# A change to a kernel

A Trainium2 kernel in raw Bass. Each change is traced through the code before it is run; then its result is given, and at the end why.

## The inputs

From the reference program:

~~~python
kernel_name = 'mk_xattn_seq_d2_seqx_r4_96f1b7'
~~~

The reference program's inputs, by name, type and shape:

~~~text
x: float32 [8, 256, 256]
ctx_1024: float32 [8, 256, 256]
L0_xattn_mmha_wq: float32 [256, 256]
L0_xattn_mmha_wq_b: float32 [256]
L0_xattn_mmha_wk: float32 [256, 256]
L0_xattn_mmha_wk_b: float32 [256]
L0_xattn_mmha_wv: float32 [256, 256]
L0_xattn_mmha_wv_b: float32 [256]
L0_xattn_mmha_wo: float32 [256, 256]
L0_xattn_mmha_wo_b: float32 [256]
L0_xattn_mha_wq: float32 [256, 256]
L0_xattn_mha_wq_b: float32 [256]
L0_xattn_mha_wk: float32 [256, 256]
L0_xattn_mha_wk_b: float32 [256]
L0_xattn_mha_wv: float32 [256, 256]
L0_xattn_mha_wv_b: float32 [256]
L0_xattn_mha_wo: float32 [256, 256]
L0_xattn_mha_wo_b: float32 [256]
L0_xattn_ln1_g: float32 [256]
L0_xattn_ln1_b: float32 [256]
L0_xattn_ln2_g: float32 [256]
L0_xattn_ln2_b: float32 [256]
L0_xattn_ln3_g: float32 [256]
L0_xattn_ln3_b: float32 [256]
L0_xattn_ffn_w1: float32 [256, 1024]
L0_xattn_ffn_b1: float32 [1024]
L0_xattn_ffn_w2: float32 [1024, 256]
L0_xattn_ffn_b2: float32 [256]
L1_xattn_sa_wq: float32 [256, 256]
L1_xattn_sa_bq: float32 [256]
L1_xattn_sa_wk: float32 [256, 256]
L1_xattn_sa_bk: float32 [256]
L1_xattn_sa_wv: float32 [256, 256]
L1_xattn_sa_bv: float32 [256]
L1_xattn_sa_wo: float32 [256, 256]
L1_xattn_sa_bo: float32 [256]
L1_xattn_ca_wq: float32 [256, 256]
L1_xattn_ca_bq: float32 [256]
L1_xattn_ca_wk: float32 [256, 256]
L1_xattn_ca_bk: float32 [256]
L1_xattn_ca_wv: float32 [256, 256]
L1_xattn_ca_bv: float32 [256]
L1_xattn_ca_wo: float32 [256, 256]
L1_xattn_ca_bo: float32 [256]
L1_xattn_ln1_g: float32 [256]
L1_xattn_ln1_b: float32 [256]
L1_xattn_ln2_g: float32 [256]
L1_xattn_ln2_b: float32 [256]
L1_xattn_ln3_g: float32 [256]
L1_xattn_ln3_b: float32 [256]
L1_xattn_router_w: float32 [256, 8]
L1_xattn_router_b: float32 [8]
L1_xattn_e_w1: float32 [8, 256, 1024]
L1_xattn_e_b1: float32 [8, 1024]
L1_xattn_e_w2: float32 [8, 1024, 256]
L1_xattn_e_b2: float32 [8, 256]
~~~

## The kernel

This version passes the check below. Parts that the changes do not touch are left out, as marked.

~~~python
from contextlib import ExitStack
import numpy as np
import concourse.bass as bass
from concourse import mybir
F32 = mybir.dt.float32
F32R = mybir.dt.float32r
BF16 = mybir.dt.bfloat16
U32 = mybir.dt.uint32
I32 = mybir.dt.int32
ALU = mybir.AluOpType
ACT = mybir.ActivationFunctionType
AX_X = mybir.AxisListType.X
P = 128
B, S, D = 8, 256, 256
H, DK = 16, 16
FF, E = 1024, 8
TILES = S // P
KC = D // P
FC = FF // P
HPC = H // KC
LANES = 4
TURNS = B // LANES
CALLS = 4
NCALL = CALLS * LANES
ALL_TILES = B * TILES
# ... lines 26 to 28 left out
GROUP = 256
GT = GROUP // P
TOP = 2
REGION = 2 * B * S
EXPERT_TILES = REGION // GROUP
SLOT_TILES = (TOP * B * S + E * (GROUP - 1)) // GROUP
assert SLOT_TILES % 2 == 1
# ... lines 36 to 42 stand in the diff
       "vector": {"max": 0.5, "q": 1.7, "k": 1.7, "wo": 1.2, "down": 2, "turn": 0.5, "out": 0.6, "ln": 1.3, "apply": 3, "router": 0.5},
       "gpsimd": {"T": 1, "ln": 1.4},
       "sync": {"ctx": 2, "q": 2, "k": 2, "shift": 1, "store": 1}}
MAX_PACE = 0.75
CAUSAL = (True, False, True, False)
def plan_slot(s):
    steps = []
    if 0 <= s - 3 < NCALL:
        c, lane = divmod(s - 3, LANES)
        steps += [(0.9, "weigh", lane, (c, 3)), (1.3, "out", lane, (c, 1)), (2.5, "turn", lane, c), (3.5, "out_T", lane, c), (5, "wo", lane, c)]
        if c == 1:
            steps += [(5.5, "ln", lane, FFN), (5.5, "apply", lane, FFN), (9.2, "T", lane, FFN)]
            steps += [(10.2 + j, "up", lane, j) for j in range(FC // 2)]
            steps += [(14.4, "down", lane, FFN)]
# ... lines 57 to 64 stand in the diff
        steps += [(25, "free", lane, "late") for lane in (2, 3)]
        steps += [(0, "load", lane, "early") for lane in (0, 1)]
    if s < NCALL:
        c, lane = divmod(s, LANES)
        if c == 0:
            steps += [(1, "ctx", lane, 0)]
        if s == 0:
            steps += [(0, "ln", lane, c), (0, "apply", lane, c)]
        steps += [(1.5, "T", lane, c), (4, "q", lane, c), (6.5, "k", lane, c), (9, "v", lane, c)]
    if s + 1 < NCALL and (s + 1) // LANES != 2:
        c, lane = divmod(s + 1, LANES)
        steps += [(5.5, "ln", lane, c), (5.5, "apply", lane, c)]
    if 0 <= s - 1 < NCALL:
        c, lane = divmod(s - 1, LANES)
        steps += [(MAX_PACE * h, "max", lane, (c, h)) for h in range(H)]
        steps += [(MAX_PACE * H + 1.4, "shift", lane, c)]
    if 0 <= s - 2 < NCALL:
        c, lane = divmod(s - 2, LANES)
        steps += [(h + 0.1, "head", lane, (c, h)) for h in range(H)]
        steps += [(4 * g + 5.6, "weigh", lane, (c, g)) for g in range(3)]
        steps += [(10.7, "out", lane, (c, 0))]
    return [(s * H + at, kind, lane, arg) for at, kind, lane, arg in steps]
STEPS = sorted((step for s in range(NCALL + 3) for step in plan_slot(s)), key=lambda step: step[0])
def count_steps():
    place, total = {}, {}
    for _, kind, lane, arg in STEPS:
# ... lines 91 to 96 left out
USES = {"ctx": 1, "T": 1, "q": 1, "k": 1, "v": 1, "shift": 1, "turn": 2, "out_T": 1, "wo": 1, "up": 1, "down": 1, "final_T": 1, "router": 1, "rank": 1}
def count_work():
    uses, n = {}, 0
    for _, kind, lane, arg in STEPS:
# ... lines 101 to 104 left out
WORK, WORK_TOTAL, WORK_PER_BANK = count_work()
def build(nc, t, out):
    with ExitStack() as ctx:
        def sb(name, shape, dt=F32):
            return ctx.enter_context(nc.sbuf_tensor(name, shape, dt))
        x_rows = nc.dram_tensor("x_rows", [B, S, D], F32).ap()
        slots_x = nc.dram_tensor("slots_x", [X_TILES * GROUP, D], F32).ap()
        ident = sb("ident", [P, P])
        minus_half = sb("minus_half", [P, TILES])
        eps = sb("eps", [P, TILES])
        top = sb("top", [P, ALL_TILES, E])
# ... lines 116 to 125 stand in the diff
        def ring(n, name, shape, dt=F32):
            return [sb(f"{name}{i}", shape, dt) for i in range(n)]
        def psum(name):
            return ctx.enter_context(nc.psum_tensor(name, [P, 512], F32))
        def sem(name):
            return ctx.enter_context(nc.semaphore(name))
        wq = [sb(f"wq{c}", [P, KC, D]) for c in range(CALLS)]
        wk = [sb(f"wk{c}", [P, KC, D]) for c in range(CALLS)]
        wv = [sb(f"wv{c}", [P, KC, D]) for c in range(CALLS)]
        wo = [sb(f"wo{c}", [P, KC, D]) for c in range(CALLS)]
        w1 = sb("w1", [P, KC, FF])
        w2 = sb("w2", [P, FC, D])
# ... lines 138 to 141 left out
        bo = sb("bo", [P, CALLS, D])
        b2 = sb("b2", [P, D])
# ... lines 144 to 146 left out
        post = {3: "L1_xattn_ln1", FINAL: "L1_xattn_ln2"}
        gain = {k: sb(f"gain_{k}", [P, D]) for k in post}
        shift = {k: sb(f"shift_{k}", [P, D]) for k in post}
# ... lines 150 to 152 left out
        x = ring(LANES, "x", [P, TILES, D])
        cT = ring(LANES, "cT", [P, KC, S])
# ... lines 155 to 157 left out
        ctx_in = ring(2, "ctx_in", [P, TILES, D])
        h = ring(2, "h", [P, TILES, D])
# ... lines 160 to 165 left out
        before = sb("before", [P, P], BF16)
# ... lines 167 to 170 left out
        index_f = sb("index_f", [P, TILES, TOP])
        chosen = [sb(f"chosen{i}", [P, TILES, E]) for i in range(TOP)]
        both = sb("both", [P, TILES * E], BF16)
# ... lines 174 to 180 stand in the diff
        probs = ring(8, "probs", [P, TILES * S])
        inv_sum = sb("inv_sum", [P, TILES, H])
        o = sb("o", [P, TILES, D])
# ... lines 184 to 189 left out
        centred = sb("centred", [P, TILES, D])
# ... lines 191 to 202 left out
        x_in = [sem(f"x_in{i}") for i in range(LANES)]
# ... lines 204 to 228 left out
        x_ready = sem("x_ready")
        hidden_ready = sem("hidden_ready")
        final_T_ready = sem("final_T_ready")
# ... lines 232 to 241 stand in the diff
            return it * TOTAL[kind] + PLACE[kind, lane, arg] + 1
        def filled(it, kind, lane, arg, j=0):
            return it * WORK_TOTAL + WORK[kind, lane, arg, j][0] + 1
        def bank(kind, lane, arg, j=0):
            return work[WORK[kind, lane, arg, j][1]]
        def freed(kind, lane, arg, j=0):
            return work_free[WORK[kind, lane, arg, j][1]]
        def bank_uses(it, kind, lane, arg, j=0):
            _, b, k = WORK[kind, lane, arg, j]
# ... lines 251 to 253 left out
        def run(it, step, lag):
            own = [(at + lag.get(kind, 0), kind, lane, arg) for at, kind, lane, arg in STEPS if kind in step]
            for _, kind, lane, arg in sorted(own, key=lambda one: one[0]):
                step[kind](it, lane, arg)
# ... lines 258 to 262 left out
        SCATTER = 16 * TOP * TILES
# ... lines 264 to 270 left out
        def _(sp):
# ... lines 272 to 288 left out
            sp.dma_start(slots_x[E * REGION:E * REGION + GROUP, :].rearrange("(g p) d -> p g d", p=P), zeros[:].unsqueeze(1).to_broadcast([P, GT, D])).then_inc(zeroed, 16)
            def stack_q(it, lane, c):
                buf = (c * LANES + lane) % 3
                sp.wait_ge(q_hi_ready, nth(it, "q", lane, c))
                for half in range(KC):
                    for row in (0, 2 * DK):
                        at = half * 64 + row
                        sp.dma_start(q_stack[buf][at:at + DK].bitcast(F32), q_hi[:, half, :].bitcast(F32)).then_inc(stacked[buf], 16)
                rows = q_stack[buf][3 * DK:3 * DK + 65:64].bitcast(F32)
                sp.dma_start(rows, zeros[0:2].unsqueeze(1).to_broadcast([2, HPC, S])).then_inc(stacked[buf], 16)
                sp.wait_ge(q_lo_ready, nth(it, "q", lane, c))
                for half in range(KC):
                    at = half * 64 + DK
                    sp.dma_start(q_stack[buf][at:at + DK].bitcast(F32), q_lo[:, half, :].bitcast(F32)).then_inc(stacked[buf], 16)
            def stack_k(it, lane, c):
                buf = (c * LANES + lane) % 3
                sp.wait_ge(k_hi_ready, nth(it, "k", lane, c))
                for half in range(KC):
                    for row in (0, DK):
                        at = half * 64 + row
                        sp.dma_start(k_stack[buf][at:at + DK].bitcast(F32), k_hi[:, half, :].bitcast(F32)).then_inc(stacked[buf], 16)
                sp.wait_ge(k_lo_ready, nth(it, "k", lane, c))
                for half in range(KC):
                    at = half * 64 + 2 * DK
                    sp.dma_start(k_stack[buf][at:at + DK].bitcast(F32), k_lo[:, half, :].bitcast(F32)).then_inc(stacked[buf], 16)
            def stack_shift(it, lane, c):
                sp.wait_ge(shift_T_ready, nth(it, "shift", lane, c))
# ... lines 316 to 318 left out
            def next_context(it, lane, _):
                sp.wait_ge(ctx_T_ready, nth(it, "ctx", lane, 0))
# ... lines 321 to 324 left out
            def store(it, lane, _):
                sp.wait_ge(work_full, filled(it, "final_T", lane, FINAL))
                sp.dma_start(rows_of(x_rows, it, lane), x[lane][:]).then_inc(stored, 16)
            def load(it, lane, when):
                if when == "late":
                    sp.wait_ge(x_free[lane - 2], it + FREE_AT_FIRST)
                    load_x(it, lane)
                else:
                    sp.wait_ge(scattered[lane], SCATTER * (it + 1))
# ... lines 334 to 337 left out
            for lane in (0, 1):
                sp.wait_ge(x_in[lane], 16 * (TURNS + 1))
            for lane in range(LANES):
                sp.wait_ge(scattered[lane], SCATTER * TURNS)
            for i in range(2):
                sp.wait_ge(ctx_loaded[i], 16 * (2 * TURNS + 1))
        @block.gpsimd
        def _(pool):
# ... lines 346 to 354 left out
            pool.iota(next_slot[:], pattern=[[REGION, E]], base=0, channel_multiplier=0, allow_small_or_imprecise_dtypes=True)
# ... lines 356 to 360 left out
            for m in (ident, ident_b):
# ... lines 362 to 366 left out
            pool.sem_inc(consts, 1)
            def inverse_root(it, lane, stage):
                pool.wait_ge(var_ready, nth(it, "ln", lane, stage))
                pool.tensor_tensor(var_eps[:], mean_var[:, :, 1], eps[:], ALU.add)
                pool.drain()
                pool.tensor_tensor(rstd[:], var_eps[:], minus_half[:], ALU.pow).then_inc(rstd_ready, 1)
            pool.wait_ge(loaded_rows, 16 * FIRST_ROWS)
            def add_bias(it, lane, stage):
                if stage == 1 and lane == 0:
                    pool.wait_ge(loaded_rest, 16 * REST_ROWS)
                pool.wait_ge(work_full, filled(it, "T", lane, stage))
# ... lines 378 to 385 stand in the diff
                    for j in range(TOP):
                        pool.indirect_dma_start(slots_x, bass.IndirectOffsetOnAxis(ap=slots[lane][:, j, i:i + 1], axis=0), x[lane][:, i, :], None).then_inc(scattered[lane], 16)
            def free_x(it, lane, _):
                pool.wait_ge(scattered[lane], SCATTER * (it + 1))
                pool.sem_inc(x_free[lane - 2], 1)
            with pool.Fori(0, TURNS) as it:
                run(it, {"ln": inverse_root, "T": add_bias, "scatter": scatter, "free": free_x}, LAG["gpsimd"])
        @block.tensor
        def _(pe):
# ... lines 395 to 401 stand in the diff
                return bank(kind, lane, arg, j)
            def transpose_rows(dst, src):
                for k in range(KC):
                    for i in range(TILES):
                        last = pe.transpose(dst[:, k * S + i * P:k * S + (i + 1) * P], src[:, i, k * P:(k + 1) * P], ident[:])
                return last
            def ctx_T(it, lane, _):
                pe.wait_ge(ctx_loaded[lane % 2], 16 * (it * 2 + lane // 2 + 1))
                transpose_rows(take(it, "ctx", lane, 0), ctx_in[lane % 2]).then_inc(work_full, 1)
# ... lines 411 to 428 left out
            def project_k(it, lane, c):
                if not CAUSAL[c]:
                    pe.wait_ge(ctx_T_ready, nth(it, "ctx", lane, 0))
# ... lines 432 to 455 left out
            def shift_T(it, lane, c):
# ... lines 457 to 478 left out
            def weigh_values(it, lane, arg):
                c, g = arg
                n = c * LANES + lane
                dst, at = pv[g // 2], (g % 2) * S
# ... lines 483 to 494 left out
            def turn(it, lane, c):
                n = c * LANES + lane
                for i in range(2):
                    pe.wait_ge(u_ready[i], call(it, n) + 1 + FREE_AT_FIRST)
                for qt in range(TILES):
                    dst = take(it, "turn", lane, c, qt)
                    for g in range(H // 4):
                        last = pe.transpose(dst[:, g * P:(g + 1) * P], u[n % 2][:, g, qt * P:(qt + 1) * P], ident[:])
                    last.then_inc(work_full, 1)
            def out_T(it, lane, c):
                pe.wait_ge(o_ready, nth(it, "turn", lane, c))
                transpose_rows(take(it, "out_T", lane, c), o).then_inc(work_full, 1)
            def out_project(it, lane, c):
                pe.wait_ge(oT_ready, nth(it, "out_T", lane, c))
                project_rows(it, "wo", lane, c, wo[c], oT, KC)
            def final_T(it, lane, stage):
                pe.wait_ge(h_ready, nth(it, "ln", lane, stage))
                transpose_rows(take(it, "final_T", lane, stage), x[lane]).then_inc(work_full, 1)
            def router(it, lane, stage):
                pe.wait_ge(final_T_ready, nth(it, "final_T", lane, stage))
# ... lines 515 to 524 left out
            def up(it, lane, j):
# ... lines 526 to 534 left out
            def down(it, lane, _):
                pe.wait_ge(hidden_ready, nth(it, "up", lane, FC // 2 - 1))
# ... lines 537 to 542 left out
        def _(act):
# ... lines 544 to 561 left out
            for k, name in post.items():
                act.dma_start(gain[k][:], t[name + "_g"].partition_broadcast(P)).then_inc(loaded_rest, 16)
                act.dma_start(shift[k][:], t[name + "_b"].partition_broadcast(P)).then_inc(loaded_rest, 16)
# ... lines 565 to 570 left out
            def ctx_T(it, lane, _):
                act.wait_ge(work_full, filled(it, "ctx", lane, 0))
                act.activation(cT[lane][:].rearrange("p k s -> p (k s)"), bank("ctx", lane, 0)[:], ACT.Copy).then_inc(freed("ctx", lane, 0), 1)
                act.drain()
                act.sem_inc(ctx_T_ready, 1)
            def rows_T(it, lane, stage):
# ... lines 577 to 587 left out
                act.sem_inc(hT_ready, 1)
            def final_T(it, lane, stage):
                act.wait_ge(work_full, filled(it, "final_T", lane, stage))
# ... lines 591 to 604 stand in the diff
                    for half in range(KC):
                        last = act.activation(dst[:, half, :], bank(kind, lane, c)[:, half * S:(half + 1) * S], ACT.Identity, bias=bias[:, c, half:half + 1])
                    last.then_inc(ready, 1)
                return step
            def shift_T(it, lane, c):
                act.wait_ge(work_full, filled(it, "shift", lane, c))
                act.activation(neg_max_T[:], bank("shift", lane, c)[0:H, 0:S], ACT.Copy).then_inc(shift_T_ready, 1)
                act.drain()
                act.sem_inc(freed("shift", lane, c), 1)
            def values(it, lane, c):
                act.wait_ge(work_full, filled(it, "v", lane, c))
                act.activation(v[(c * LANES + lane) % 3][:, :, :, 0:DK], bank("v", lane, c)[:].rearrange("p (t h d) -> p t h d", t=TILES, d=DK), ACT.Copy).then_inc(freed("v", lane, c), 1)
                act.drain()
                act.sem_inc(v_ready, 1)
            def out_T(it, lane, c):
                act.wait_ge(work_full, filled(it, "out_T", lane, c))
                for k in range(KC):
                    last = act.activation(oT[:, k, :], bank("out_T", lane, c)[:, k * S:(k + 1) * S], ACT.Identity, bias=bv[:, c, k:k + 1])
                last.then_inc(oT_ready, 1)
                act.drain()
                act.sem_inc(freed("out_T", lane, c), 1)
            def up(it, lane, j):
                act.wait_ge(work_full, filled(it, "up", lane, j))
                for m in range(2):
                    f = 2 * j + m
                    act.activation(hidden[:, f, :], bank("up", lane, j)[:, m * S:(m + 1) * S], ACT.Relu, bias=b1[:, f:f + 1])
                act.drain()
                act.sem_inc(freed("up", lane, j), 1)
                act.sem_inc(hidden_ready, 1)
            def exps(it, lane, arg):
                c, hd = arg
                n = c * LANES + lane
                width = S + P if CAUSAL[c] else TILES * S
                act.wait_ge(s2_full, call(it, n) * H + hd + 1)
                if hd % 4 == 0:
                    act.wait_ge(weighed[hd // 4 % 2], call(it, n) * 2 + hd // 8 + FREE_AT_FIRST)
# ... lines 641 to 647 stand in the diff
                dve.memset(k_stack[i][:].bitcast(F32), 1.0)
                dve.memset(q_stack[i][:].bitcast(F32), 0.0)
            dve.drain()
# ... lines 651 to 661 left out
            def norm(it, lane, stage):
# ... lines 663 to 671 left out
                dve.sem_inc(var_ready, 1)
# ... lines 673 to 686 left out
            def lo_part(kind, hi, dst, bias, hi_ready, ready):
                def step(it, lane, c):
                    if c == 1 and lane == 0:
                        dve.wait_ge(loaded_rest, 16 * REST_ROWS)
                    dve.wait_ge(hi_ready, nth(it, kind, lane, c))
                    for half in range(KC):
                        dve.scalar_tensor_tensor(out=dst[:, half, :], in0=bank(kind, lane, c)[:, half * S:(half + 1) * S], scalar=bias[:, c, half:half + 1],
                                                 in1=hi[:, half, :].bitcast(F32), op0=ALU.add, op1=ALU.subtract)
                    dve.drain()
                    dve.sem_inc(ready, 1)
                    dve.sem_inc(freed(kind, lane, c), 1)
# ... lines 698 to 714 left out
            def normalise(it, lane, c):
                for qt in range(TILES):
                    dve.wait_ge(work_full, filled(it, "turn", lane, c, qt))
# ... lines 718 to 720 left out
                    dve.tensor_tensor(o[:, qt, :].rearrange("p (h d) -> p h d", d=DK), src[:, :, 0:DK],
                                      inv_sum[:, qt, :].unsqueeze(2).to_broadcast([P, H, DK]), ALU.mult).then_inc(freed("turn", lane, c, qt), 1)
                dve.drain()
                dve.sem_inc(o_ready, 1)
            def residual(it, kind, lane, arg, stage):
# ... lines 726 to 729 left out
                dve.sem_inc(freed(kind, lane, arg), 1)
            def choose(it, lane, stage):
                dve.wait_ge(work_full, filled(it, "router", lane, stage))
                src = bank("router", lane, stage)[:, 0:TILES * E].rearrange("p (t e) -> p t e", e=E)
                dve.tensor_tensor(logits[:], src, router_b[:].unsqueeze(1).to_broadcast([P, TILES, E]), ALU.add).then_inc(freed("router", lane, stage), 1)
# ... lines 735 to 740 left out
                dve.tensor_copy(top[:, bass.ds((it * LANES + lane) * TILES, TILES), :], ordered[:])
# ... lines 742 to 745 left out
                for i in range(TOP):
                    dve.tensor_tensor(chosen[i][:], iota_e[:].unsqueeze(1).to_broadcast(wide), index_f[:, :, i:i + 1].to_broadcast(wide), ALU.is_equal)
                dve.drain()
                dve.tensor_tensor(both[:].rearrange("p (t e) -> p t e", e=E), chosen[0][:], chosen[1][:], ALU.add).then_inc(both_ready, 1)
            def give_slots(it, lane, stage):
                dve.wait_ge(work_full, filled(it, "rank", lane, stage))
                src = bank("rank", lane, stage)[:, 0:2 * TILES * E].rearrange("p (w t e) -> p w t e", w=2, e=E)
                for i in range(TILES):
                    dve.tensor_tensor(slot_e[:, i, :], src[:, 0, i, :], next_slot[:], ALU.add)
                    dve.drain()
                    dve.tensor_tensor(next_slot[:], src[:, 1, i, :], next_slot[:], ALU.add)
                    dve.drain()
                dve.sem_inc(freed("rank", lane, stage), 1)
                for i in range(TOP):
                    dve.tensor_tensor(slot_chosen[i][:], chosen[i][:], slot_e[:], ALU.mult)
                dve.drain()
                for i in range(TOP):
# ... lines 763 to 770 stand in the diff
                              "max": row_max, "out": copy_out, "turn": normalise,
                              "wo": lambda it, lane, c: residual(it, "wo", lane, c, c),
                              "down": lambda it, lane, _: residual(it, "down", lane, FFN, FFN),
                          "router": choose, "rank": give_slots}, LAG["vector"])
def count_residuals():
    place, n = {}, 0
    for _, kind, lane, arg in STEPS:
        if kind in ("wo", "down"):
            place[kind, lane, arg] = n
# ... lines 780 to 786 stand in the diff
        def two(name, shape, dt=F32):
            return [sb(f"{name}{i}", shape, dt) for i in range(2)]
        def sem(name):
            return ctx.enter_context(nc.semaphore(name))
        x_all = sb("x_all", [P, ALL_TILES, D])
        b1 = sb("e_b1", [P, E, FC])
        gain = sb("ln3_gain", [P, D])
        shift = sb("ln3_shift", [P, D])
# ... lines 795 to 800 stand in the diff
        past = sb("past", [P, PLACES, E])
        tiles_past = sb("tiles_past", [P, PLACES, E])
        passed = sb("passed", [P, PLACES])
        start = sb("start", [P, PLACES])
        source_f = sb("source_f", [P, PLACES])
        tile_expert = sb("tile_expert", [P, PLACES], I32)
        tile_source = sb("tile_source", [P, PLACES], I32)
# ... lines 808 to 819 left out
        w2 = sb("e_w2", [P, FC, D])
        w1_hi, w1_lo = two("e_w1_hi", [P, KC, FF], F32R), two("e_w1_lo", [P, KC, FF], F32R)
        w2_hi, w2_lo = two("e_w2_hi", [P, FC, D], F32R), two("e_w2_lo", [P, FC, D], F32R)
        b1_e = two("e_b1_", [P, FC])
        b2_e = two("e_b2_", [P, D])
        rows = two("rows", [P, GT, D])
        rows_hi, rows_lo = two("rows_hi", [P, KC, GROUP], F32R), two("rows_lo", [P, KC, GROUP], F32R)
        hidden = sb("e_hidden", [P, FC, GROUP])
        hidden_hi, hidden_lo = two("e_hidden_hi", [P, FC, GROUP], F32R), two("e_hidden_lo", [P, FC, GROUP], F32R)
        result = two("result", [P, GT, D])
        GOT = 4
        got = [sb(f"got{i}", [P, TOP, TILES, D]) for i in range(GOT)]
# ... lines 832 to 835 left out
        centred = sb("centred_e", [P, TILES, D])
        y = two("e_y", [P, TILES, D])
        bank = [ctx.enter_context(nc.psum_tensor(f"moe{i}", [P, 512], F32)) for i in range(8)]
        up_bank, down_bank, turn_bank = bank[0:4], bank[4:6], bank[6:8]
        slots_y = nc.dram_tensor("slots_y", [SLOT_TILES * GROUP, D], F32).ap()
        x_tiles = slots_x.rearrange("(s g p) d -> p (s g) d", p=P, g=GT)
        y_tiles = slots_y.rearrange("(s g p) d -> p (s g) d", p=P, g=GT)
        gate = sem("gate")
# ... lines 844 to 849 stand in the diff
        w1_loaded, w2_loaded = sem("w1_loaded"), sem("w2_loaded")
        b2_loaded = [sem(f"b2_loaded{i}") for i in range(2)]
        rows_loaded = [sem(f"rows_loaded{i}") for i in range(2)]
# ... lines 853 to 855 left out
        w2_lo_ready = sem("w2_lo_ready")
# ... lines 857 to 859 left out
        up_full = sem("up_full")
# ... lines 861 to 864 left out
        down_full = sem("down_full")
# ... lines 866 to 873 left out
        QUARTERS = FC // 2
# ... lines 875 to 877 left out
        def _(sp):
# ... lines 879 to 882 left out
            def expert(s):
                return sp.value_load(tile_expert[0:1, bass.ds(s, 1)], min_val=0, max_val=E - 1)
            def source(s):
                return sp.value_load(tile_source[0:1, bass.ds(s, 1)], min_val=0, max_val=E * EXPERT_TILES)
            def fetch_first(e):
                sp.dma_start(w1[:], w1_rows[:, bass.ds(e * KC, KC), :]).then_inc(w1_loaded, 16)
            def fetch_second(e):
                sp.dma_start(w2[:], w2_rows[:, bass.ds(e * FC, FC), :]).then_inc(w2_loaded, 16)
            def fetch_bias(e, i):
                sp.dma_start(b2_e[i][:].unsqueeze(1), t["L1_xattn_e_b2"][bass.ds(e, 1), :].partition_broadcast(P)).then_inc(b2_loaded[i], 16)
            def fetch_rows(at, i):
                sp.dma_start(rows[i][:], x_tiles[:, bass.ds(at * GT, GT), :]).then_inc(rows_loaded[i], 16)
            def write(s, i):
                sp.wait_ge(result_ready, s + 1)
                sp.dma_start(y_tiles[:, bass.ds(s * GT, GT), :], result[i][:]).then_inc(written[i], 16)
            sp.wait_ge(tiles_known, 1)
            e0, e1 = expert(0), expert(1)
            fetch_first(e0)
# ... lines 901 to 907 stand in the diff
            fetch_first(e1)
            sp.wait_ge(w2_lo_ready, QUARTERS)
            fetch_second(e1)
            fetch_bias(e1, 1)
            sp.dma_start(x_all[:], x_rows.rearrange("b (t p) d -> p (b t) d", p=P)).then_inc(x_loaded, 16)
            sp.dma_start(gain[:], t["L1_xattn_ln3_g"].partition_broadcast(P)).then_inc(small, 16)
            sp.dma_start(shift[:], t["L1_xattn_ln3_b"].partition_broadcast(P)).then_inc(small, 16)
            def step(n, i, e, at):
                sp.wait_ge(rows_T_full, n + 1)
                fetch_rows(at, i)
                sp.wait_ge(w1_lo_ready, (n + 2) * QUARTERS)
# ... lines 919 to 938 stand in the diff
                sp.wait_ge(rows_loaded[i], 16 * (PAIRS + 2 - i))
            out_rows = out.rearrange("b (t p) d -> p (b t) d", p=P)
# ... lines 941 to 946 left out
        def _(pool):
# ... lines 948 to 950 left out
            pool.sem_inc(made, 1)
            def second_high(s, i):
                pool.wait_ge(w2_loaded, 16 * (s + 1))
                pool.sem_inc(gate, 1)
# ... lines 955 to 966 stand in the diff
            def inverse_root(b):
                pool.wait_ge(var_ready, b + 1)
                pool.tensor_tensor(rstd[:], var_eps[:], minus_half[:], ALU.pow).then_inc(rstd_ready, 1)
            for b in range(B):
                if b >= GOT:
                    pool.wait_ge(summed, b - GOT + 1)
                for m in range(TILES):
                    for j in range(TOP):
                        at = j * ALL_TILES + b * TILES + m
                        pool.indirect_dma_start(got[b % GOT][:, j, m, :], None, slots_y, bass.IndirectOffsetOnAxis(ap=result_slot[:, at:at + 1], axis=0)).then_inc(gathered[b], 16)
# ... lines 977 to 980 left out
        def _(pe):
            def turn(n, i, nth):
                pe.wait_ge(rows_loaded[i], 16 * nth)
                for k in range(KC):
                    for m in range(GT):
                        last = pe.transpose(turn_bank[i][:, k * GROUP + m * P:k * GROUP + (m + 1) * P], rows[i][:, m, k * P:(k + 1) * P], ident[:])
                last.then_inc(rows_T_full, 1)
# ... lines 988 to 991 left out
            def up(n, i):
                pe.wait_ge(rows_lo_ready, n + 1)
                for q in range(QUARTERS):
                    pe.wait_ge(w1_lo_ready, n * QUARTERS + q + 1)
                    if not isinstance(n, int):
                        pe.wait_ge(hidden_ready, (n - 1) * QUARTERS + q + 1)
                    for m in range(2):
                        f = 2 * q + m
                        for k in range(KC):
                            last = pair_products(up_bank[q][:, m * GROUP:(m + 1) * GROUP], [w[i][:, k, f * P:(f + 1) * P] for w in (w1_hi, w1_lo)],
                                                 [r[i][:, k, :] for r in (rows_hi, rows_lo)], k == 0, k == KC - 1)
                    last.then_inc(up_full, 1)
            def down(n, i):
                for m in range(GT):
                    for f in range(FC):
                        if m == 0 and f % 2 == 0:
                            pe.wait_ge(w2_lo_ready, n * QUARTERS + f // 2 + 1)
                            pe.wait_ge(hidden_lo_ready, n * QUARTERS + f // 2 + 1)
                        last = pair_products(down_bank[i][:, m * D:(m + 1) * D], [h[i][:, f, m * P:(m + 1) * P] for h in (hidden_hi, hidden_lo)],
                                             [w[i][:, f, :] for w in (w2_hi, w2_lo)], f == 0, f == FC - 1)
# ... lines 1012 to 1022 stand in the diff
        def _(act):
            def first_high(s, i, q):
                if q == 0:
# ... lines 1026 to 1034 stand in the diff
                    if not isinstance(n, int):
                        act.wait_ge(hidden_lo_ready, (n - 1) * QUARTERS + q + 1)
                    act.wait_ge(up_full, n * QUARTERS + q + 1)
                    for m in range(2):
                        f = 2 * q + m
                        last = act.activation(hidden[:, f, :], up_bank[q][:, m * GROUP:(m + 1) * GROUP], ACT.Gelu, bias=b1_e[i][:, f:f + 1])
# ... lines 1041 to 1052 stand in the diff
                    step(j * 2 + 2 - i, i)
        @block.vector
        def _(dve):
# ... lines 1056 to 1061 stand in the diff
            then(dve.tensor_scalar(tiles_i[:], counts[:], float(GROUP - 1), None, ALU.add))
            then(dve.tensor_scalar(tiles_i[:], tiles_i[:], GROUP.bit_length() - 1, None, ALU.logical_shift_right))
            dve.tensor_copy(tiles_f[:], tiles_i[:])
            then(dve.tensor_copy(ends[0][:], tiles_i[:]))
            at = 0
            for step in (1, 2, 4):
                dve.tensor_copy(ends[1 - at][:, 0:step], ends[at][:, 0:step])
                then(dve.tensor_tensor(ends[1 - at][:, step:], ends[at][:, step:], ends[at][:, :-step], ALU.add))
                at = 1 - at
            end = ends[at]
            then(dve.tensor_tensor(past[:], end[:].unsqueeze(1).to_broadcast([P, PLACES, E]), iota_s[:].unsqueeze(2).to_broadcast([P, PLACES, E]), ALU.is_le))
            dve.tensor_tensor(tiles_past[:], past[:], tiles_f[:].unsqueeze(1).to_broadcast([P, PLACES, E]), ALU.mult)
            then(dve.tensor_reduce(passed[:], past[:], AX_X, ALU.add))
            dve.tensor_reduce(start[:], tiles_past[:], AX_X, ALU.add)
            dve.tensor_scalar(tile_expert[:], passed[:], float(E - 1), None, ALU.min)
            then(dve.scalar_tensor_tensor(out=source_f[:], in0=passed[:], scalar=float(EXPERT_TILES), in1=iota_s[:], op0=ALU.mult, op1=ALU.add))
            then(dve.tensor_tensor(source_f[:], source_f[:], start[:], ALU.subtract))
            then(dve.tensor_scalar(tile_source[:], source_f[:], float(E * EXPERT_TILES), None, ALU.min))
            dve.sem_inc(tiles_known, 1)
            def fetch_bias(s, i):
                e = dve.value_load(tile_expert[0:1, bass.ds(s, 1)], min_val=0, max_val=E - 1)
                dve.tensor_copy(b1_e[i][:].unsqueeze(1), b1[:, bass.ds(e, 1), :]).then_inc(b1_ready, 1)
            def first_low(s, i, q):
                dve.wait_ge(w1_hi_ready, s * QUARTERS + q + 1)
                cols = slice(q * 2 * P, (q + 1) * 2 * P)
                dve.tensor_tensor(w1_lo[i][:, :, cols], w1[:, :, cols], w1_hi[i][:, :, cols].bitcast(F32), ALU.subtract).then_inc(w1_lo_ready, 1)
            def second_low(s, i, q):
                dve.wait_ge(w2_hi_ready, s * QUARTERS + q + 1)
                dve.tensor_tensor(w2_lo[i][:, 2 * q:2 * q + 2, :], w2[:, 2 * q:2 * q + 2, :], w2_hi[i][:, 2 * q:2 * q + 2, :].bitcast(F32), ALU.subtract).then_inc(w2_lo_ready, 1)
            def rows_low(n, i):
                dve.wait_ge(rows_hi_ready, n + 1)
                dve.tensor_tensor(rows_lo[i][:].rearrange("p k g -> p (k g)"), turn_bank[i][:], rows_hi[i][:].bitcast(F32).rearrange("p k g -> p (k g)"), ALU.subtract).then_inc(rows_lo_ready, 1)
            def hidden_low(n, i, q):
                dve.wait_ge(hidden_hi_ready, n * QUARTERS + q + 1)
                dve.tensor_tensor(hidden_lo[i][:, 2 * q:2 * q + 2, :], hidden[:, 2 * q:2 * q + 2, :], hidden_hi[i][:, 2 * q:2 * q + 2, :].bitcast(F32), ALU.subtract).then_inc(hidden_lo_ready, 1)
            def add_bias(n, i, nth):
                dve.wait_ge(b2_loaded[i], 16 * nth)
                dve.wait_ge(written[i], 16 * nth)
                dve.wait_ge(down_full, n + 1)
                dve.tensor_tensor(result[i][:], down_bank[i][:].rearrange("p (g d) -> p g d", g=GT), b2_e[i][:].unsqueeze(1).to_broadcast([P, GT, D]), ALU.add).then_inc(result_ready, 1)
            def shares():
                dve.wait_ge(exps, 1)
                then(dve.tensor_reduce(total[:], gap[:], AX_X, ALU.add))
                then(dve.reciprocal(total[:], total[:]))
                then(dve.tensor_tensor(gap[:, :, 0:TOP], gap[:, :, 0:TOP], total[:].unsqueeze(2).to_broadcast([P, ALL_TILES, TOP]), ALU.mult))
                dve.tensor_tensor(ratio[:], gap[:, :, 1], gap[:, :, 0], ALU.subtract).then_inc(gaps, 1)
                dve.wait_ge(exps, 2)
                then(dve.tensor_scalar(total[:], ratio[:], 1.0, None, ALU.add))
                then(dve.reciprocal(share[:, :, 0], total[:]))
                then(dve.tensor_tensor(share[:, :, 1], ratio[:], share[:, :, 0], ALU.mult))
            def result_places():
                dve.tensor_copy(picked_f[:], slot_of[:].rearrange("p j t -> p (j t)"))
                then(dve.tensor_scalar(expert_i[:], slot_of[:].rearrange("p j t -> p (j t)"), REGION.bit_length() - 1, None, ALU.logical_shift_right))
                dve.tensor_copy(expert_f[:], expert_i[:])
                then(dve.tensor_tensor(moved[:], end[:], tiles_f[:], ALU.subtract))
                then(dve.scalar_tensor_tensor(out=moved[:], in0=iota_e[:], scalar=-float(EXPERT_TILES), in1=moved[:], op0=ALU.mult, op1=ALU.add))
                shape = [P, picks, E]
                then(dve.tensor_tensor(is_expert[:], expert_f[:].unsqueeze(2).to_broadcast(shape), iota_e[:].unsqueeze(1).to_broadcast(shape), ALU.is_equal))
                then(dve.tensor_tensor(is_expert[:], is_expert[:], moved[:].unsqueeze(1).to_broadcast(shape), ALU.mult))
                then(dve.tensor_reduce(expert_f[:], is_expert[:], AX_X, ALU.add))
# ... lines 1122 to 1132 stand in the diff
            fetch_bias(0, 0)
# ... lines 1134 to 1152 stand in the diff
            for b in range(B):
                rows_b = range(b * TILES, (b + 1) * TILES)
                dve.wait_ge(gathered[b], 16 * TOP * TILES)
                for j in range(TOP):
# ... lines 1157 to 1160 left out
                    then(last)
                for m in rows_b:
                    last = dve.bn_stats(stats[:, m - b * TILES, :], x_all[:, m, :])
                then(last)
                for m in range(TILES):
                    last = dve.bn_aggr(mean_var[:, m, :], stats[:, m, :])
                then(last)
# ... lines 1168 to 1170 left out
                then(last)
# ... lines 1172 to 1174 left out
                for m in range(TILES):
                    last = dve.scalar_tensor_tensor(out=y[b % 2][:, m, :], in0=centred[:, m, :], scalar=rstd[:, m:m + 1], in1=shift[:], op0=ALU.mult, op1=ALU.add)
# ... lines 1177 to 1192 left out
~~~

## The check

Each version is built for the chip and then run in the instruction-level simulator with its race detector on. The run must end, and the outputs must be finite and agree with the reference within bounds. A version can fail by a data race, a semaphore race, a deadlock, NaN or inf, wrong values, a read of memory that it has not written, or a refusal by the build. The simulator fills memory that was never written with NaN and refuses most reads of bytes that still belong to an earlier tile.

## Change 1, to the kernel above

~~~diff
--- before.py
+++ after.py
@@ -36,7 +36,6 @@
 PAIRS = SLOT_TILES // 2
 PLACES = SLOT_TILES + 2
 X_TILES = E * EXPERT_TILES + 1
-TAILS_AT_FIRST = 16 * E
 WRITTEN_AT_FIRST = 16
 FFN, FINAL = "ffn", "final"
 LAG = {"scalar": {"ctx": 1, "T": 0.5, "q": 1, "k": 1, "v": 1, "out_T": 0.5, "up": 0.7, "head": 0.3, "shift": 0.5, "final_T": 0.5},
@@ -57,8 +56,6 @@
         elif c == CALLS - 1:
             steps += [(5.5, "ln", lane, FINAL), (5.5, "apply", lane, FINAL), (12, "store", lane, FINAL), (12, "final_T", lane, FINAL),
                       (14.4, "router", lane, FINAL), (19, "rank", lane, FINAL), (21, "scatter", lane, FINAL)]
-            if lane == LANES - 1:
-                steps += [(24, "tails", lane, FINAL)]
     if s in (0, 1):
         steps += [(8, "load", s + 2, "late")]
     if s == NCALL + 2:
@@ -116,10 +113,9 @@
         slot_of = sb("slot_of", [P, TOP, ALL_TILES], U32)
         next_slot = sb("next_slot", [P, E])
         zeros = sb("zeros", [P, S])
-        tails_zeroed = ctx.enter_context(nc.semaphore("tails_zeroed"))
-        attention_part(nc, t, x_rows, slots_x, zeros, tails_zeroed, ident, minus_half, eps, top, slot_of, next_slot)
-        moe_part(nc, t, out, x_rows, slots_x, tails_zeroed, ident, minus_half, top, slot_of, next_slot)
-def attention_part(nc, t, x_rows, slots_x, zeros, tails_zeroed, ident, minus_half, eps, top, slot_of, next_slot):
+        attention_part(nc, t, x_rows, slots_x, zeros, ident, minus_half, eps, top, slot_of, next_slot)
+        moe_part(nc, t, out, x_rows, slots_x, zeros, ident, minus_half, top, slot_of, next_slot)
+def attention_part(nc, t, x_rows, slots_x, zeros, ident, minus_half, eps, top, slot_of, next_slot):
     with ExitStack() as ctx:
         def sb(name, shape, dt=F32):
             return ctx.enter_context(nc.sbuf_tensor(name, shape, dt))
@@ -174,7 +170,6 @@
         slot_e = sb("slot_e", [P, TILES, E])
         slot_chosen = [sb(f"slot_chosen{i}", [P, TILES, E]) for i in range(TOP)]
         slot_f = sb("slot_f", [P, TOP, TILES])
-        free_slot = sb("free_slot", [P, E], I32)
         slots = [sb(f"slots{i}", [P, TOP, TILES], U32) for i in range(LANES)]
         neg_max = sb("neg_max", [P, TILES, H])
         neg_max_T = sb("neg_max_T", [H, S], F32R)
@@ -232,10 +227,8 @@
         both_ready = sem("both_ready")
         slots_ready = sem("slots_ready")
         scattered = [sem(f"scattered{i}") for i in range(LANES)]
+        x_free = [sem(f"x_free{i}") for i in range(2)]
         zeroed = sem("zeroed")
-        x_free = [sem(f"x_free{i}") for i in range(2)]
-        counted = sem("counted")
-        tails_gate = sem("tails_gate")
         gate = sem("scatter_gate")
         stored = sem("stored")
         def nth(it, kind, lane, arg):
@@ -378,8 +371,6 @@
                 row = b2[:] if stage == FFN else bo[:, stage, :]
                 pool.tensor_tensor(x[lane][:], x[lane][:], row.unsqueeze(1).to_broadcast([P, TILES, D]), ALU.add).then_inc(x_biased, 1)
             def scatter(it, lane, stage):
-                if lane == 0:
-                    pool.wait_ge(tails_zeroed, 16 * E * it + TAILS_AT_FIRST)
                 pool.wait_ge(slots_ready, nth(it, "rank", lane, stage))
                 pool.sem_inc(gate, 1)
                 for i in range(TILES):
@@ -395,7 +386,6 @@
             for free in (*x_free, *work_free, *s1_free, *u_ready, *weighed):
                 pe.sem_inc(free, FREE_AT_FIRST)
             pe.sem_inc(probs_ready, len(s2))
-            pe.sem_inc(tails_zeroed, TAILS_AT_FIRST)
             pe.wait_ge(consts, 1)
             def take(it, kind, lane, arg, j=0):
                 pe.wait_ge(freed(kind, lane, arg, j), bank_uses(it, kind, lane, arg, j))
@@ -591,14 +581,6 @@
                 act.activation(hT[lane % 2][:].rearrange("p k s -> p (k s)"), bank("final_T", lane, stage)[:], ACT.Copy).then_inc(final_T_ready, 1)
                 act.drain()
                 act.sem_inc(freed("final_T", lane, stage), 1)
-            def tails(it, lane, _):
-                for i in range(LANES):
-                    act.wait_ge(scattered[i], SCATTER * (it + 1))
-                act.wait_ge(counted, it + 1)
-                act.sem_inc(tails_gate, 1)
-                for e in range(E):
-                    at = act.value_load(free_slot[0:1, e:e + 1], min_val=0, max_val=E * REGION - GROUP)
-                    act.dma_start(slots_x[bass.ds(at, GROUP), :].rearrange("(g p) d -> p g d", p=P), zeros[:].unsqueeze(1).to_broadcast([P, GT, D])).then_inc(tails_zeroed, 16)
             def hi_part(kind, dst, bias, ready):
                 def step(it, lane, c):
                     act.wait_ge(work_full, filled(it, kind, lane, c))
@@ -641,7 +623,7 @@
                 act.activation(probs[hd % 8][:, 0:width], s2[hd % 2][:, 0:width], ACT.Exp, scale=SCALE).then_inc(probs_ready, 1)
             with act.Fori(0, TURNS) as it:
                 run(it, {"ctx": ctx_T, "v": values, "T": rows_T, "q": hi_part("q", q_hi, bq, q_hi_ready), "k": hi_part("k", k_hi, bk, k_hi_ready),
-                              "shift": shift_T, "head": exps, "out_T": out_T, "up": up, "final_T": final_T, "tails": tails}, LAG["scalar"])
+                              "shift": shift_T, "head": exps, "out_T": out_T, "up": up, "final_T": final_T}, LAG["scalar"])
         @block.vector
         def _(dve):
             for i in range(2):
@@ -763,8 +745,6 @@
                     dve.tensor_reduce(slot_f[:, i, :], slot_chosen[i][:], AX_X, ALU.add)
                 dve.drain()
                 dve.tensor_copy(slots[lane][:], slot_f[:]).then_inc(slots_ready, 1)
-                if lane == LANES - 1:
-                    dve.tensor_copy(free_slot[:], next_slot[:]).then_inc(counted, 1)
                 dve.tensor_copy(slot_of[:, :, bass.ds((it * LANES + lane) * TILES, TILES)], slot_f[:])
             with dve.Fori(0, TURNS) as it:
                 run(it, {"ln": norm, "apply": apply_norm, "q": lo_part("q", q_hi, q_lo, bq, q_hi_ready, q_lo_ready), "k": lo_part("k", k_hi, k_lo, bk, k_hi_ready, k_lo_ready),
@@ -780,7 +760,7 @@
             n += 1
     return place
 X_PLACE = count_residuals()
-def moe_part(nc, t, out, x_rows, slots_x, tails_zeroed, ident, minus_half, top, slot_of, next_slot):
+def moe_part(nc, t, out, x_rows, slots_x, zeros, ident, minus_half, top, slot_of, next_slot):
     with ExitStack() as ctx:
         def sb(name, shape, dt=F32):
             return ctx.enter_context(nc.sbuf_tensor(name, shape, dt))
@@ -795,6 +775,7 @@
         iota_e = sb("iota_e", [P, E])
         iota_s = sb("iota_s", [P, PLACES])
         counts = sb("counts", [P, E])
+        free_slot = sb("free_slot", [P, E], I32)
         tiles_i = sb("tiles_i", [P, E], I32)
         tiles_f = sb("tiles_f", [P, E])
         ends = [sb(f"ends{i}", [P, E]) for i in range(2)]
@@ -844,6 +825,8 @@
         small = sem("small_loaded")
         x_loaded = sem("x_loaded")
         made = sem("made")
+        counted = sem("counted")
+        tails_zeroed = sem("tails_zeroed")
         gaps, exps = sem("gaps"), sem("exps")
         tiles_known = sem("tiles_known")
         results_known = sem("results_known")
@@ -901,7 +884,7 @@
             fetch_second(e0)
             fetch_bias(e0, 0)
             at0, at1 = source(0), source(1)
-            sp.wait_ge(tails_zeroed, 16 * E * TURNS + TAILS_AT_FIRST)
+            sp.wait_ge(tails_zeroed, 16 * E)
             fetch_rows(at0, 0)
             fetch_rows(at1, 1)
             sp.wait_ge(w1_lo_ready, QUARTERS)
@@ -919,20 +902,18 @@
                 fetch_first(e)
             e2, at2 = expert(2), source(2)
             step(0, 0, e2, at2)
-            sp.wait_ge(w2_lo_ready, 2 * QUARTERS)
-            fetch_second(e2)
             with sp.Fori(0, PAIRS) as j:
                 for i in (1, 0):
                     n = j * 2 + 2 - i
                     e, next_e, at = expert(n + 2), expert(n + 1), source(n + 2)
                     step(n, i, e, at)
+                    sp.wait_ge(w2_lo_ready, (n + 1) * QUARTERS)
+                    fetch_second(next_e)
                     write(n - 1, 1 - i)
                     fetch_bias(next_e, 1 - i)
-                    sp.wait_ge(w2_lo_ready, (n + 2) * QUARTERS)
-                    fetch_second(e)
             write(last_tile, 0)
             sp.wait_ge(w1_loaded, 16 * (SLOT_TILES + 2))
-            sp.wait_ge(w2_loaded, 16 * (SLOT_TILES + 2))
+            sp.wait_ge(w2_loaded, 16 * (SLOT_TILES + 1))
             sp.wait_ge(b2_loaded[0], 16 * (PAIRS + 1))
             sp.wait_ge(b2_loaded[1], 16 * (PAIRS + 1))
             for i in range(2):
@@ -955,12 +936,11 @@
                 for q in range(QUARTERS):
                     pool.tensor_copy(w2_hi[i][:, 2 * q:2 * q + 2, :], w2[:, 2 * q:2 * q + 2, :]).then_inc(w2_hi_ready, 1)
             second_high(0, 0)
-            second_high(1, 1)
             with pool.Fori(0, PAIRS) as j:
                 for i in (1, 0):
                     n = j * 2 + 2 - i
-                    pool.wait_ge(down_full, n)
-                    second_high(n + 1, 1 - i)
+                    pool.wait_ge(up_full, n * QUARTERS + 1)
+                    second_high(n, i)
             for i in range(2):
                 pool.wait_ge(written[i], 16 * (PAIRS + 1 - i) + WRITTEN_AT_FIRST)
             pool.wait_ge(results_known, 1)
@@ -1012,11 +992,12 @@
                 last.then_inc(down_full, 1)
             turn(0, 0, 1)
             up(0, 0)
+            turn(1, 1, 1)
             with pe.Fori(0, PAIRS) as j:
                 for i in (1, 0):
                     n = j * 2 + 2 - i
-                    turn(n, i, j + 2 - i)
                     up(n, i)
+                    turn(n + 1, 1 - i, j + 2)
                     down(n - 1, 1 - i)
             down(last_tile, 0)
         @block.scalar
@@ -1026,9 +1007,10 @@
                     act.wait_ge(w1_loaded, 16 * (s + 1))
                 cols = slice(q * 2 * P, (q + 1) * 2 * P)
                 act.activation(w1_hi[i][:, :, cols], w1[:, :, cols], ACT.Copy).then_inc(w1_hi_ready, 1)
-            def step(n, i):
+            def rows_high(n, i):
                 act.wait_ge(rows_T_full, n + 1)
                 act.activation(rows_hi[i][:].rearrange("p k g -> p (k g)"), turn_bank[i][:], ACT.Copy).then_inc(rows_hi_ready, 1)
+            def step(n, i):
                 act.wait_ge(b1_ready, n + 1)
                 for q in range(QUARTERS):
                     first_high(n + 1, 1 - i, q)
@@ -1041,12 +1023,18 @@
                     last.then_inc(hidden_ready, 1)
                     act.drain()
                     act.activation(hidden_hi[i][:, 2 * q:2 * q + 2, :], hidden[:, 2 * q:2 * q + 2, :], ACT.Copy).then_inc(hidden_hi_ready, 1)
+                rows_high(n + 1, 1 - i)
+            act.wait_ge(counted, 1)
+            for e in range(E):
+                at = act.value_load(free_slot[0:1, e:e + 1], min_val=0, max_val=E * REGION - GROUP)
+                act.dma_start(slots_x[bass.ds(at, GROUP), :].rearrange("(g p) d -> p g d", p=P), zeros[:].unsqueeze(1).to_broadcast([P, GT, D])).then_inc(tails_zeroed, 16)
             act.wait_ge(gaps, 1)
             act.activation(gap[:].rearrange("p t e -> p (t e)"), gap[:].rearrange("p t e -> p (t e)"), ACT.Exp).then_inc(exps, 1)
             for q in range(QUARTERS):
                 first_high(0, 0, q)
             act.wait_ge(gaps, 2)
             act.activation(ratio[:], ratio[:], ACT.Exp).then_inc(exps, 1)
+            rows_high(0, 0)
             step(0, 0)
             with act.Fori(0, PAIRS) as j:
                 for i in (1, 0):
@@ -1056,6 +1044,8 @@
             def then(_):
                 dve.drain()
             wide = [P, ALL_TILES, E]
+            then(dve.tensor_copy(free_slot[:], next_slot[:]))
+            dve.sem_inc(counted, 1)
             dve.tensor_tensor(gap[:], top[:], top[:, :, 0:1].to_broadcast(wide), ALU.subtract).then_inc(gaps, 1)
             dve.wait_ge(made, 1)
             then(dve.scalar_tensor_tensor(out=counts[:], in0=iota_e[:], scalar=-float(REGION), in1=next_slot[:], op0=ALU.mult, op1=ALU.add))
@@ -1122,11 +1112,13 @@
                 then(dve.scalar_tensor_tensor(out=result_slot[:], in0=expert_f[:], scalar=float(GROUP), in1=picked_f[:], op0=ALU.mult, op1=ALU.add))
                 dve.sem_inc(results_known, 1)
             def step(n, i):
-                rows_low(n, i)
-                fetch_bias(n + 1, 1 - i)
                 for q in range(QUARTERS):
                     first_low(n + 1, 1 - i, q)
                     hidden_low(n, i, q)
+                rows_low(n + 1, 1 - i)
+                for q in range(QUARTERS):
+                    second_low(n, i, q)
+                fetch_bias(n + 1, 1 - i)
             for i in range(2):
                 dve.sem_inc(written[i], WRITTEN_AT_FIRST)
             dve.wait_ge(small, 16)
@@ -1134,19 +1126,14 @@
             for q in range(QUARTERS):
                 first_low(0, 0, q)
             shares()
-            for q in range(QUARTERS):
-                second_low(0, 0, q)
+            rows_low(0, 0)
             step(0, 0)
-            for q in range(QUARTERS):
-                second_low(1, 1, q)
             result_places()
             with dve.Fori(0, PAIRS) as j:
                 for i in (1, 0):
                     n = j * 2 + 2 - i
                     step(n, i)
                     add_bias(n - 1, 1 - i, j + 1)
-                    for q in range(QUARTERS):
-                        second_low(n + 1, 1 - i, q)
             add_bias(last_tile, 0, PAIRS + 1)
             dve.wait_ge(small, 16 * SMALL_LOADS)
             dve.wait_ge(x_loaded, 16)
~~~

### Trace

1. The diff, hunk by hunk.
 - `TAILS_AT_FIRST`, the "tails" steps, and the attention-side `free_slot`, `counted`, `tails_gate` and `tails_zeroed` go; `zeros` is passed to `moe_part`.
 - Pool `scatter` loses its `tails_zeroed` wait; PE loses an increment; ACT loses `tails`; DVE loses the `free_slot` copy.
 - MoE gains `free_slot`, `counted` and `tails_zeroed`. ACT zeroes the tails once, and SP waits `16 * E`.
 - SP's `fetch_second` moves: `w2_lo_ready` (n+1)*4, then `next_e`. Final `w2_loaded` is 16*(SLOT_TILES+1).
 - Pool `second_high(n, i)` follows `up_full` n*4+1.
 - PE order becomes up(n), turn(n+1), down(n-1).
 - ACT `rows_high` is split off and runs one tile ahead.
 - DVE: `rows_low(n+1)`, `second_low(n)` and `fetch_bias(n+1)` sit at the end of `step`.

2. Constants. SLOT_TILES = (4096+2040)//256 = 23, PAIRS = 11, PLACES = 25, QUARTERS = 4. `n = j * 2 + 2 - i` runs 1..22 with buffer i = n mod 2.

3. Does the attention part lose a needed order? ACT's removed waits were `scattered` and `counted`, guarding only the tail writes. Pool's removed wait ordered scatters of the next turn after tail zeroing, which no longer happens per turn. Reuse of `x[lane]` and `slots[lane]` has its own path: the early load waits `scattered[lane]`, and the late one waits `x_free`, raised after pool waits `scattered`; DVE's next pass over that lane follows the load.

4. Tail zeroing. DVE copies `next_slot` into `free_slot`, drains, then `dve.sem_inc(counted, 1)`; ACT waits it before `value_load`. Expert e has at most 2048 tokens in a REGION of 4096, so rows count..count+255 stay in its region and off scattered rows. The largest start is below E*REGION-GROUP = 32512. Eight DMAs give 128, and SP's `sp.wait_ge(tails_zeroed, 16 * E)` is the whole total, so no partial count can satisfy it. Both row fetches follow that wait. A partial last tile reads fewer than 256 rows past the count, all zeroed. Tiles past the total clamp to source 128, the group zeroed in attention. `zeros` is [P, 256] and matches D.
 The block boundary's ordering is not printed; next_slot is DVE's own drained data, and `ident`, `x_rows` and `top` cross the same boundary.

5. Start-up deadlock? ACT: counted, DMAs, gaps 1, exp, first_high(0), gaps 2, exp, rows_high(0,0), step(0,0). DVE: counted, gaps, tiles_known, first_low(0), shares, rows_low(0,0), step(0,0). SP reaches fetch_first(e0) after tiles_known. DVE step(0) needs first_high(1), hence w1_loaded 32. SP issues `fetch_first(e1)` after w1_lo_ready 4 and before its wait on w2_lo_ready 4, so the latter, now raised only near the end of DVE step(0), does not block it. rows_low(1) needs turn(1,1,1), whose rows were fetched in the prologue. second_low(0) needs pool second_high(0,0), which waits only for w2. Then SP goes on. No cycle.

6. n=1. PE up(1): rows_lo_ready 2, w1_lo_ready 5.., hidden_ready 1..; all come from step(0). ACT needs b1_ready 2, from fetch_bias(1,1) at the end of DVE step(0). turn(2,0,2) needs the second load of rows[0], issued by SP step(0) after rows_T_full 1. Pool passes up_full 5; w2_loaded 32 comes from the prologue's e1. SP: w1_lo_ready 12, w2_lo_ready 8, fetch_second(e2), write(0) after add_bias(0), which needs down(0). All are reachable in order.

7. Middle trip n. SP's waits in order are rows_T_full n+1, w1_lo (n+2)*4, w2_lo (n+1)*4 and result_ready n; DVE raises the last three in the order first_low(n+1), second_low(n), add_bias(n-1), which matches. turn(n+1) wants a tile SP issued in step(n-1); SP's earlier write(n-2) comes after that fetch. No circular wait appears.

8. Can `second_high(n, i)` overwrite w2_hi[i] while down(n-2, i) reads it? PE program order has down(n-2) in trip n-1, before up(n). The Trainium skill's TensorE page states that matmuls start and complete in program order, so up_full n*4+1 covers it. DVE's read by second_low(n-2) precedes first_low(n), for which up(n) waits. w2_lo[i] follows w2_hi_ready and is covered too.

9. Does down(n-1) overwrite down_bank[1-i] before add_bias(n-3) has read it? PE has no explicit wait there. Its `pe.wait_ge(w2_lo_ready, n * QUARTERS + f // 2 + 1)` with n-1 is met only by second_low(n-1), in DVE step(n-1), after add_bias(n-3) in trip n-2. The moved second_low still carries that order.

10. turn_bank[1-i]: turn(n+1) follows up(n), which waited rows_lo_ready n+1, so rows_high and rows_low of n-1 are over. rows_hi[1-i] is rewritten after ACT has seen up_full of tile n, past up(n-1). rows_lo[1-i] follows rows_hi_ready. rows[i] is refilled only after turn(n).

11. b1_e[1-i]: ACT's reads in step(n-1) ended before hidden_hi_ready, which hidden_low(n-1) waited. hidden_hi[i]: up_full of n again covers down(n-2). The single w2 is refilled after second_low, itself after pool's copy.

12. Last trip n=22. turn(23, 1, 12): rows[1] loads are tiles 1,3,..,23, twelve. rows[0] gets 0..24, thirteen; the tail waits 16*13 and 16*12 agree. w2 loads: e0, e1, e2..e23 = 24 = SLOT_TILES+1. second_low 0..22 gives 92 = 23*4, SP's last wait. w1 loads are 25, matching SLOT_TILES+2. expert(24) lies within PLACES. down(22) has its inputs from step(22).

13. Space and legality: MoE grows by 32 bytes per partition, attention shrinks by the same. Pool touches only SBUF; ACT and DVE read PSUM as before. The f32-to-int32 copy and the dynamic DMA keep their form.

14. Weighing: no wait lacks an increment, and every reused buffer has a path to its last reader. The riskiest access is pool's w2_hi write under `pool.wait_ge(up_full, n * QUARTERS + 1)`, closed by PE order; beside it stands down_bank, closed by second_low(n-1) following add_bias(n-3). Remaining doubt lies in the omitted lines and the block boundary. The forecast is a pass.

Verdict before the run: it passes the check (chance of passing: 90 in 100).

### Result

The version passed the check.

## Why change 1 passed

A near version deadlocked:

~~~text
DeadlockException: Deadlock detected!
simulate(): machine quiescent with 9 timeline(s) still parked — deadlock:
  Core 0: DVE waits for ACT, ACT waits for DVE.
  The program has branches, so an instruction said to be still to come may never run.
  Core 0: DVE is stuck at I-11721 (TensorTensor, kernel.py:1083): rows_hi_ready (Sem182) is 0 and must be >= 1. ACT I-11510 (Activation, kernel.py:1012) would add 1, but comes 1 instruction after I-11508, where ACT is stuck; 3 more instructions would add to it.
[cut]
~~~

From that version to this one:

~~~diff
--- before.py
+++ after.py
@@ -1126,6 +1126,6 @@
             for q in range(QUARTERS):
                 first_low(0, 0, q)
+            shares()
             rows_low(0, 0)
-            shares()
             step(0, 0)
             result_places()
~~~

The easiest place to break is the start-up handshake between ACT and DVE. ACT runs `act.wait_ge(gaps, 2)`, the `ratio` exponential, and only then the newly separate `rows_high(0, 0)`, which raises `rows_hi_ready`. The second `gaps` increment is inside DVE's `shares()`. DVE must therefore run `shares()` before `rows_low(0, 0)`, whose `dve.wait_ge(rows_hi_ready, n + 1)` needs 1. This version does. `shares()` itself needs `exps` 1 and 2: ACT gives the first before `first_high(0, 0, q)`, and the second right after `gaps` reaches 2.

The near version puts `rows_low(0, 0)` first. Its run reports DVE stuck at TensorTensor I-11721 with `rows_hi_ready` 0, needing at least 1. ACT's I-11510 would raise it, but ACT is stuck earlier, at I-11508. That is likely the `ratio` exponential held by `gaps` 2; the cut message does not name that wait.

The rule comes from the code: each engine follows its own program order, so no wait may stand ahead of the increment that its producer needs. Before the change, both sides kept this order through `step(0, 0)`: `rows_low` opened DVE's step after `shares()`, and the row copy opened ACT's step after `gaps` 2.

The trace in hindsight. The forecast was right. Step 5 decided it: it lists ACT as "gaps 2, exp, rows_high(0,0)" and DVE as "shares, rows_low(0,0)", the order that the near version reverses. It does not say that `shares()` supplies `gaps` 2, and step 14 names other accesses as riskiest. The recounts hold: 24 loads of w2, 25 of w1, 92 for `w2_lo_ready`, 13 and 12 row loads. Steps 4 and 14 leave the block boundary and omitted lines open; the pass shows no fault there in the simulator, and a chip was not run.

To carry over. When work is split out of a per-tile step and run one tile ahead, list both engines' prologues in program order and check that each engine raises what the other needs before its own new wait.
